# A change to a kernel

A Trainium2 kernel in raw Bass. Each change is traced through the code before it is run; then its result is given, and at the end why.

## The inputs

From the reference program:

~~~python
kernel_name = 'mk_gnn_preln_d4_gnn_r32_91e867'
~~~

The reference program's inputs, by name, type and shape:

~~~text
x: float32 [3125, 96]
src: int32 [100000]
dst: int32 [100000]
edge_attr_32: float32 [100000, 32]
edge_attr_96: float32 [100000, 96]
L1_gnn_W1: float32 [96, 96]
L1_gnn_b1: float32 [96]
L1_gnn_W2: float32 [96, 96]
L1_gnn_b2: float32 [96]
L1_gnn_W3: float32 [96, 96]
L1_gnn_b3: float32 [96]
L2_gnn_W1: float32 [96, 96]
L2_gnn_b1: float32 [96]
L2_gnn_W2: float32 [96, 96]
L2_gnn_b2: float32 [96]
L3_gnn_mW1: float32 [128, 96]
L3_gnn_mb1: float32 [96]
L3_gnn_mW2: float32 [96, 96]
L3_gnn_mb2: float32 [96]
L3_gnn_gW1: float32 [128, 96]
L3_gnn_gb1: float32 [96]
L3_gnn_gW2: float32 [96, 1]
L3_gnn_gb2: float32 [1]
L3_gnn_uW1: float32 [192, 96]
L3_gnn_ub1: float32 [96]
L3_gnn_uW2: float32 [96, 96]
L3_gnn_ub2: float32 [96]
L3_gnn_ln_g: float32 [96]
L3_gnn_ln_b: float32 [96]
~~~

## The kernel

This version passes the check below. Parts that the changes do not touch are left out, as marked.

~~~python
import concourse.bass as bass
from concourse import mybir
from contextlib import ExitStack
N = 3125
D = 96
DE = 32
E = 100000
NP = 125
# ... lines 9 to 14 stand in the diff
NPAIR = ET // 2
CW = N + 3
BANK = 512
HOPS = 10
ALPHA = 0.1
BETA = 0.9
THETA = BETA ** HOPS + ALPHA * sum(BETA ** i for i in range(HOPS))
LIFT = 64.0
EPS = 1e-5
LOADS = 23
FAR = 8192.0
SPAN = 64
RING = 7
LAG = 2
PICKED = 5
FIRST_HALF = 16
EDGES = 4
ON = 2
BY = GT - ON
# ... lines 34 to 37 left out
SLOTS = 3
STEPS = 8191
WIN = 20
NW = -(-N // WIN)
WB = 4
WG = 12
ROUND = 12582912.0
WROW = 28
# ... lines 46 to 51 left out
I32 = mybir.dt.int32
# ... lines 53 to 57 left out
def within(nc, value, most):
    return nc.s_assert_within(value, 0, most, skip_runtime_bounds_check_because=
                              "the tables that the bounds are read from hold it in this range for any edges")
class Chain:
    def __init__(self, engine, sem):
        self.engine, self.sem, self.count = engine, sem, 0
    def __call__(self, instruction):
        self.count += 1
        instruction.then_inc(self.sem, 1)
        self.engine.wait_ge(self.sem, self.count)
# ... lines 68 to 89 left out
class Memory:
    def __init__(self, nc, ctx, stage):
        self.nc, self.ctx, self.stage = nc, ctx, stage
    def sb(self, name, shape, dt):
        return self.ctx.enter_context(self.nc.sbuf_tensor(f"{self.stage}_{name}", shape, dt))
    def ps(self, name, shape, dt):
        return self.ctx.enter_context(self.nc.psum_tensor(f"{self.stage}_{name}", shape, dt))
    def sem(self, name):
        return self.ctx.enter_context(self.nc.semaphore(f"{self.stage}_{name}"))
def count_edges(nc, g, x, src, dst, dst_groups):
    with ExitStack() as ctx:
# ... lines 101 to 111 left out
        wins = work[0:1, 0:2 * (NW // WG + 1) * WROW].bitcast(I32)
        ones = m.sb("ones", [NP, 1], F16)
        low = g["counts"][:, :].bitcast(F32)
        dst_i = low[:, 6000:6000 + ET].bitcast(I32)
# ... lines 116 to 120 left out
        groups_i = low[:NG, 0:1024].bitcast(I32)
# ... lines 122 to 125 left out
        before = low[:, 2600:2728]
# ... lines 127 to 141 left out
        loaded = m.sem("loaded"); made = m.sem("made"); chain = m.sem("chain")
# ... lines 143 to 151 left out
        def slot_parts(of, at):
            slot = within(nc, of.snap(at), BANK)
            return slot, [hot[i][:, bass.ds(slot, WIN * NT)] for i in range(2)], near[:, bass.ds(slot, 256)]
        def windows(of, i, n=WG, lows=False):
            row = wins[0:1, bass.ds(i * WROW, n + 1 + n if lows else n + 1)]
            _, got = nc.values_load_multi_w_load_instructions(
                row, engines=[of], min_val=0, max_val=NW * NPAIR,
                skip_runtime_bounds_check_because="the table is made on the chip from the numbers of pairs")
            return [v & PAIRS for v in got[0:n + 1]], got[n + 1:]
        @block.sync
        def _(sp):
# ... lines 163 to 167 left out
        def _(pool):
            nc.gpsimd.iota(first, [[WIN, NW]], base=0, channel_multiplier=0,
                           allow_small_or_imprecise_dtypes=True).then_inc(made, 1)
            nc.gpsimd.iota(last, [[WIN, NW]], base=WIN - 1, channel_multiplier=0,
                           allow_small_or_imprecise_dtypes=True).then_inc(made, 1)
            nc.gpsimd.iota(tile_no, [[1, GT]], base=0, channel_multiplier=GT,
                           allow_small_or_imprecise_dtypes=True).then_inc(made, 1)
# ... lines 175 to 178 left out
            nc.gpsimd.memset(zeros, 0.0).then_inc(made, 1)
            pool.wait_ge(placed, 4)
            nc.gpsimd.affine_select(out=ident[:, :], in_=ident[:, :], compare_op=ALU.not_equal, fill=1.0,
                                    base=0, pattern=[[-1, 128]], channel_multiplier=1).then_inc(made, 1)
            nc.gpsimd.affine_select(out=before, in_=before, compare_op=ALU.is_gt, fill=0.0,
                                    base=0, pattern=[[1, 128]], channel_multiplier=-1).then_inc(made, 1)
            nc.gpsimd.affine_select(out=starts, in_=starts, compare_op=ALU.is_gt, fill=0.0,
                                    base=0, pattern=[[1, NW + 1]], channel_multiplier=-1).then_inc(made, 1)
            nc.gpsimd.affine_select(out=starts_far, in_=starts_far, compare_op=ALU.is_gt, fill=0.0,
                                    base=-128, pattern=[[1, NW + 1]], channel_multiplier=-1).then_inc(made, 1)
            nc.gpsimd.iota(start_at[:, :], [[-WIN * NT, NW + 2]], base=0, channel_multiplier=0,
                           allow_small_or_imprecise_dtypes=True).then_inc(made, 1)
            nc.gpsimd.iota(iota, [[1, WIN * NT]], base=0, channel_multiplier=0,
                           allow_small_or_imprecise_dtypes=True).then_inc(made, 1)
            nc.gpsimd.iota(pairs2, [[1, 128], [0, 2]], base=0, channel_multiplier=0,
                           allow_small_or_imprecise_dtypes=True).then_inc(made, 1)
        @block.scalar
        def _(act):
# ... lines 197 to 199 left out
            def empty(w, b, wide, end, j=None):
                act.wait_ge(used, end + 2)
                if j is not None:
                    shift_keys(w + 2, j)
                to = g["counts"][0:NP, :].rearrange("p (h w) -> p h w", w=CW)[:, :, bass.ds(w * WIN, wide)]
                got = sums[0:NP, b, 0:WIN * NT].rearrange("p (t h) -> p h t", h=NT)[:, :, 0:wide]
                nc.scalar.activation(to, got, ACT.Copy).then_inc(emptied[b], 1)
# ... lines 207 to 209 left out
            with act.Fori(0, NW // WG) as i:
                bounds, _ = windows(mybir.EngineType.Activation, i)
                for j in range(WG):
                    empty(i * WG + j, j % WB, WIN, bounds[j + 1], j)
            bounds, _ = windows(mybir.EngineType.Activation, NW // WG, NW % WG)
            for j in range(NW % WG):
                w = NW - NW % WG + j
                empty(w, j % WB, min(WIN, N - w * WIN), bounds[j + 1])
# ... lines 218 to 220 left out
        def _(dve):
            link = Chain(dve, chain)
            dve.wait_ge(loaded, 64)
            dve.wait_ge(made, 11)
# ... lines 225 to 236 left out
            numbers = tile_no.unsqueeze(1).to_broadcast(wide)
            link(nc.vector.tensor_tensor(in_hi, in_hi, numbers, ALU.mult))
            link(nc.vector.tensor_scalar(tile_no, tile_no, -(FAR + 1.0), None, ALU.add))
            link(nc.vector.tensor_tensor(in_lo, in_lo, numbers, ALU.mult))
# ... lines 241 to 245 left out
            link(nc.vector.tensor_scalar(strides, strides, 1.0 / SPAN, 0.5 / SPAN - 0.5, ALU.mult, ALU.add))
# ... lines 247 to 263 left out
                link(nc.vector.tensor_reduce(row[:, 0:1], wins_ps[0:n, 256 * a:256 * a + NG], AX, ALU.min))
                link(nc.vector.tensor_reduce(row[:, 1:2], wins_ps[0:n, 256 * a + 128:256 * a + 128 + NG], AX, ALU.max))
                link(nc.vector.tensor_scalar(row[:, 1:2], row[:, 1:2], 1.0, None, ALU.max))
                link(nc.vector.tensor_scalar(row[:, 0:1], row[:, 0:1], FAR, None, ALU.add))
                link(nc.vector.tensor_scalar(row[:, 2:3], row[:, 1:2], -1.0, None, ALU.add))
                link(nc.vector.tensor_tensor(row[:, 0:1], row[:, 0:1], row[:, 2:3], ALU.min))
                link(nc.vector.tensor_tensor(row[:, 1:2], row[:, 1:2], row[:, 0:1], ALU.subtract))
                link(nc.vector.tensor_scalar(row[:, 1:2], row[:, 1:2], 0.5, 0.25, ALU.mult, ALU.add))
                link(nc.vector.tensor_scalar(row[:, 1:2], row[:, 1:2], ROUND, -ROUND, ALU.add, ALU.add))
            dve.sem_inc(spans, 1)
            dve.wait_ge(rows, 1)
            table = wins[:, :].rearrange("a (w k) -> a w k", k=WROW)
            whole, left = NW // WG, NW % WG
            got = wins_ps[0:1, 0:NW + 1]
            low_of = wins_ps[0:1, 160:160 + NW]
            for k in range(WG + 1):
                nc.vector.tensor_copy(table[:, 0:whole, k:k + 1],
                                      got[:, k:k + 1 + WG * (whole - 1)][:, ::WG].unsqueeze(2))
            nc.vector.tensor_copy(table[:, 0:whole, WG + 1:2 * WG + 1],
                                  low_of[:, 0:WG * whole].rearrange("a (w k) -> a w k", k=WG))
            nc.vector.tensor_copy(table[:, whole, 0:left + 1], got[:, WG * whole:NW + 1])
            link(nc.vector.tensor_copy(table[:, whole, left + 1:2 * left + 1], low_of[:, WG * whole:NW]))
            steps = g["steps"][:, :].rearrange("a (n k) -> a n k", k=4)
            bounds = steps_ps[0:1, 0:NG + 1].unsqueeze(2)
            nc.vector.tensor_copy(steps[:, :, 0:1], bounds[:, 0:NG, :])
            nc.vector.tensor_copy(steps[:, :, 1:2], bounds[:, 1:NG + 1, :])
            link(nc.vector.tensor_copy(steps[:, :, 2:3], steps_ps[0:1, 128:128 + NG].unsqueeze(2)))
            nc.vector.memset(g["counts"][:, :].rearrange("p (t w) -> p t w", w=CW)[:, :, N:CW], 0.0).then_inc(tables, 1)
            dve.wait_ge(tables, 1)
            at, tile, upto, turn = (dve.alloc_register(k) for k in ("at", "tile", "upto", "turn"))
            dve.reg_mov(at, 0)
            dve.reg_mov(turn, 1)
            def compare(w, j, begin, end, lo):
                nth = dve.snap(w + 1)
                dve.reg_mov(tile, lo)
                dve.reg_mov(upto, end)
                dve.wait_ge(shifted, nth)
                dve.sem_inc(begun, 1)
                with dve.Fori(begin, upto):
                    dve.wait_ge(used, turn)
                    slot, hots, nears = slot_parts(dve, at)
                    now = within(nc, dve.snap(tile), ET - 1)
                    low = src_n[:, bass.ds(now, 2)].unsqueeze(1).to_broadcast([EP, 128, 2])
                    nc.vector.tensor_tensor(nears.rearrange("p (c i) -> p c i", i=2), pairs2, low, ALU.is_equal)
# ... lines 308 to 315 left out
            with dve.Fori(0, NW // WG) as i:
                bounds, lows = windows(mybir.EngineType.DVE, i, lows=True)
                for j in range(WG):
                    compare(i * WG + j, j, bounds[j], bounds[j + 1], lows[j])
            bounds, lows = windows(mybir.EngineType.DVE, NW // WG, NW % WG, lows=True)
# ... lines 321 to 328 left out
        def _(pe):
# ... lines 330 to 332 left out
            pe.wait_ge(made, 11)
            pe.wait_ge(parts, 1)
            for a, (w0, n) in enumerate(part_w):
                nc.tensor.transpose(wins_ps[0:n, 256 * a:256 * a + NG], lo_part[:, w0:w0 + n], ident[0:NG, 0:NG])
                end = nc.tensor.transpose(wins_ps[0:n, 256 * a + 128:256 * a + 128 + NG], hi_part[:, w0:w0 + n],
                                          ident[0:NG, 0:NG])
            end.then_inc(turned, 1)
            pe.wait_ge(spans, 1)
            def row(to, column, matrix, start=True, stop=True):
                return nc.tensor.matmul(to, column, matrix, start=start, stop=stop)
# ... lines 343 to 353 left out
            def gather(nth, b, begin, end):
                pe.reg_mov(upto, end)
# ... lines 356 to 358 left out
                with pe.Fori(begin, upto):
# ... lines 360 to 368 left out
            with pe.Fori(0, NW // WG) as i:
                bounds, _ = windows(mybir.EngineType.PE, i)
                for j in range(WG):
                    gather(i * (WG // WB) + (j // WB + 1), j % WB, bounds[j], bounds[j + 1])
            bounds, _ = windows(mybir.EngineType.PE, NW // WG, NW % WG)
# ... lines 374 to 377 left out
            for m0 in range(NT):
                for k in range(NT):
                    at = k * CW + m0 * NP
                    end = nc.tensor.matmul(table_ps[:, m0:m0 + 1], g["counts"][0:NP, at:at + 128], ones[:, :],
                                           start=(k == 0), stop=(k == NT - 1))
            end.then_inc(degrees, 1)
def power_iterations(nc, g):
    with ExitStack() as ctx:
# ... lines 386 to 404 left out
        def _(act):
# ... lines 406 to 408 left out
            def highs(seen, to):
                for q, (m0, n) in enumerate(GROUPS):
                    act.wait_ge(value, seen + (q + 1))
                    nc.scalar.activation(half[to][:, m0:m0 + n, 0:D], t[:, m0:m0 + n, :],
# ... lines 413 to 423 left out
        def _(dve):
# ... lines 425 to 454 left out
            def hop(done, to):
                for q, (m0, n) in enumerate(GROUPS):
                    g0 = 4 * ((q + to + 1) % 2)
# ... lines 458 to 466 left out
                    nc.vector.tensor_tensor(half[to][:, m0:m0 + n, D:2 * D], v, half[to][:, m0:m0 + n, 0:D],
# ... lines 468 to 473 left out
            for q, (m0, n) in enumerate(GROUPS):
                g0 = 4 * ((q + 1) % 2)
                v, to = t[:, m0:m0 + n, :], x[:, m0:m0 + n, :]
# ... lines 477 to 481 left out
                link(nc.vector.tensor_tensor(to, to, v, ALU.add))
                normalize_relu(nc, link, root_asked, root_done, dve, to, h[:, m0:m0 + n, :], v,
                               s[:, :, m0:m0 + n], q + 3)
        @block.tensor
        def _(pe):
# ... lines 487 to 509 left out
def transpose_counts(nc, g, stage):
    with ExitStack() as ctx:
# ... lines 512 to 516 left out
        full = m.sem("full"); near_out = m.sem("near_out"); far_out = m.sem("far_out"); made = m.sem("made")
# ... lines 518 to 521 left out
        def _(dve):
            nc.vector.tensor_copy(ident[:, :], g["ident"][0:NP, 0:NP]).then_inc(made, 1)
            for c, (a, b, n) in enumerate(chunks):
                dve.wait_ge(full, c + 1)
                got = near[0:NP, c % 4, 0:512].rearrange("p (n w) -> p n w", w=128)[:, 0:n, 0:NP]
                if a is None:
                    for i in range(n):
                        last = nc.vector.tensor_copy(counts[:, b + i, (b + i) * NP:(b + i + 1) * NP], got[:, i, :])
                else:
                    last = nc.vector.tensor_copy(counts[:, b:b + n, a * NP:(a + 1) * NP], got)
                last.then_inc(near_out, 1)
        @block.scalar
        def _(act):
            for c, (a, b, n) in enumerate(chunks):
                if a is not None:
                    act.wait_ge(full, c + 1)
                    got = far[0:NP, c % 4, 0:512].rearrange("p (n w) -> p n w", w=128)[:, 0:n, 0:NP]
                    to = counts[:, a, b * NP:(b + n) * NP].rearrange("p (n w) -> p n w", w=NP)
                    nc.scalar.activation(to, got, ACT.Copy).then_inc(far_out, 1)
        @block.tensor
        def _(pe):
            pe.wait_ge(made, 1)
            for c, (a, b, n) in enumerate(chunks):
                if c >= 4:
                    pe.wait_ge(near_out, c - 3)
                    pe.wait_ge(far_out, c - 3 if chunks[c - 4][0] is not None else far_chunks)
                if a is not None:
                    far_chunks = c + 1
                for i in range(n):
                    at = 128 * i
                    if a is None:
# ... lines 553 to 560 left out
def convolutions(nc, g, weights, biases):
    with ExitStack() as ctx:
# ... lines 563 to 578 left out
        def _(sp):
# ... lines 580 to 587 left out
        def _(act):
# ... lines 589 to 609 left out
        def _(dve):
# ... lines 611 to 614 left out
            for c in range(3):
                for q, (m0, n) in enumerate(GROUPS):
                    k = c * ngr + q
                    dve.wait_ge(mixed, k + 1)
                    got = sums[0:NP, 2 + q % 2, 0:n * 128].rearrange("p (n w) -> p n w", w=128)[:, :, 0:D]
                    nc.vector.tensor_tensor(t[:, m0:m0 + n, :], got, spread(dinv[:, m0:m0 + n], D),
# ... lines 621 to 628 left out
                for q, (m0, n) in enumerate(GROUPS):
# ... lines 630 to 640 left out
                    else:
                        to = x[:, m0:m0 + n, :]
                        link(nc.vector.tensor_tensor(to, to, v, ALU.add))
                        normalize_relu(nc, link, root_asked, root_done, dve, to, v, t[:, m0:m0 + n, :],
# ... lines 645 to 647 left out
        def _(pe):
            for c in range(3):
# ... lines 650 to 668 left out
                    for i in range(n):
                        last = nc.tensor.transpose(sums[0:D, q % 2, i * 128:i * 128 + NP], h[:, m0 + i, :],
                                                   g["ident"][0:NP, 0:NP])
                    last.then_inc(turned, 1)
                    if q >= 1:
                        mix(q - 1)
                mix(ngr - 1)
                for q, (m0, n) in enumerate(GROUPS):
                    k = c * ngr + q
                    if q >= 2:
                        pe.wait_ge(drained, k - 1)
                    if q == 0:
                        pe.wait_ge(value, (c + 1) * ngr)
                    for i in range(n):
                        for j in range(NT):
                            if q == 0 and i == 0 and j % 4 == 0:
                                pe.wait_ge(split, c * ngr + j // 4 + 1)
                            at = j * CW + (m0 + i) * NP
# ... lines 687 to 697 stand in the diff
    return groups // 2 * PICKED + groups % 2 * 2
class GateInputs:
    def __init__(self, nc, ctx, weights):
        m = Memory(nc, ctx, "pre")
        mw1, mb1, mw2, mb2, gw1, gb1, gw2, gb2, uw1, ub1, uw2, ub2, ln_g, ln_b = weights
        self.mw1, self.gw1 = mw1, gw1
        self.iota = m.sb("iota", [EP, N + SPAN], F32)
        self.dst_f = m.sb("dst_f", [EP, ET], F32)
        self.aggT = m.sb("aggT", [D + 1, N + SPAN], F32)
        space = m.sb("space", [EP, NT * PICKED * EP], F32)
        self.pick = space[0:NP, :].bitcast(F16).rearrange("p (s t e) -> p s t e", s=2, t=NT)
        self.hT = space[0:D, 0:N]
        self.first = space[0:NP, 3136:3136 + 2 * 4 * 2 * D].rearrange("p (i n d) -> p i n d", i=2, n=4)
        self.gated = space[:, 4736:4736 + 2 * GT * D].rearrange("p (i k d) -> p i k d", i=2, k=GT)
        self.t = space[0:NP, 6272:6272 + NT * D].rearrange("p (t d) -> p t d", d=D)
        self.gate_pick = space[0:NP, 8704:8704 + NT * ON * EP].bitcast(F16).rearrange("p (t e) -> p t e", t=NT)
        self.parts = m.sb("parts", [NP, NT, 2 * D], F16)
        self.middle = m.sb("middle", [NP, 1], F32)
        self.node_no = m.sb("node_no", [NP, NT], F32)
        self.w1 = m.sb("w1", [D + DE, 2 * D], F32)
        self.wh = m.sb("wh", [D, 2 * D], F32)
        self.we = m.sb("we", [3 * DE, 2 * D], F32)
        self.b1 = m.sb("b1", [NP, 2 * D], F32)
        self.gw2 = m.sb("gw2", [EP, D], F32)
        self.gb2 = m.sb("gb2", [EP, 1], F32)
        self.mw2 = m.sb("mw2", [D + 1, D], F32)
        self.uh = m.sb("uh", [D, D], F32)
        self.ua = m.sb("ua", [D, D], F32)
        self.ub1 = m.sb("ub1", [D, 1], F32)
        self.uw2 = m.sb("uw2", [D, D], F32)
        self.ub2 = m.sb("ub2", [NP, D], F32)
        self.scale = m.sb("scale", [NP, D], F32)
        self.shift = m.sb("shift", [NP, D], F32)
        self.loaded = m.sem("loaded"); self.agg_cleared = m.sem("agg_cleared")
        self.first_out = m.sem("first_out"); self.first_stored = [m.sem(f"first_stored{i}") for i in range(2)]
        self.table = nc.dram_tensor("first_rows", [N, 2 * D], F32, kind="Internal").ap()
        row = lambda v, n: v.unsqueeze(0).to_broadcast([n, v.shape[0]])
        self.loads = [(self.wh[:, 0:D], mw1[0:D, :]), (self.wh[:, D:2 * D], gw1[0:D, :]),
                      (self.w1[:, 0:D], mw1), (self.w1[:, D:2 * D], gw1),
                      (self.b1[:, 0:D], row(mb1, NP)), (self.b1[:, D:2 * D], row(gb1, NP)),
                      (self.gw2[:, :], row(gw2.rearrange("d a -> (d a)"), EP)), (self.gb2[:, :], row(gb2, EP)),
                      (self.mw2[0:D, :], mw2), (self.mw2[D:D + 1, :], row(mb2, 1)),
                      (self.uh[:, :], uw1[0:D, :]), (self.ua[:, :], uw1[D:2 * D, :]),
                      (self.ub1[:, :], ub1.unsqueeze(1)), (self.uw2[:, :], uw2), (self.ub2[:, :], row(ub2, NP)),
                      (self.scale[:, :], row(ln_g, NP)), (self.shift[:, :], row(ln_b, NP))]
def message_layer(nc, g, src_rows, dst, edges, w1, b1, w2, b2, pre):
    with ExitStack() as ctx:
        m = Memory(nc, ctx, "msg")
        x, h, s = g["x"], g["h"], g["s"]
        table, src_i = g["h_rows"], g["src_i"]
# ... lines 748 to 751 left out
        onehot = m.sb("onehot", [EP, LAG, GT, SPAN], F32)
        src_row = m.sb("src_row", [NP, 2, PICKED * EP], I32)
        src_near = m.sb("src_near", [NP, 2, PICKED * EP], F16)
        aggT = m.sb("aggT", [D, N + SPAN], F32)
# ... lines 756 to 762 left out
        dst_i = both[:, 0:ET].bitcast(I32)
        sums = m.ps("sums", [128, 8, BANK], F32)
        total = [sums[0:D, b, 0:SPAN] for b in range(LAG)]
        got = [sums[:, 2, :].rearrange("p (i w) -> p i w", w=256),
               sums[:, 3:5, :].rearrange("p b (i w) -> p (b i) w", w=256)]
        loaded = m.sem("loaded"); made = m.sem("made"); chain = m.sem("chain")
# ... lines 769 to 783 left out
        def _(sp):
# ... lines 785 to 796 left out
            for group in range(NG):
# ... lines 798 to 806 left out
                if group == RING - 1:
                    for to, frm in pre.loads:
                        sp.dma_start(to, frm).then_inc(pre.loaded, 16)
# ... lines 810 to 814 left out
            tiles = pre.table.rearrange("(t p) d -> p t d", p=NP)
# ... lines 816 to 819 left out
        def _(pool):
            nc.gpsimd.memset(middle[:, :], -MIDDLE).then_inc(numbered, 1)
            nc.gpsimd.iota(node_no[:, :], [[NP, NT]], base=-int(MIDDLE), channel_multiplier=1,
                           allow_small_or_imprecise_dtypes=True).then_inc(numbered, 1)
            nc.gpsimd.iota(iota[:, :], [[1, N + SPAN]], base=0, channel_multiplier=0,
                           allow_small_or_imprecise_dtypes=True).then_inc(made, 1)
            nc.gpsimd.memset(aggT[:, N:N + SPAN], 0.0).then_inc(made, 1)
            pool.wait_ge(g["h_stored"], 16 * len(GROUPS))
            for group in range(NG):
# ... lines 829 to 831 left out
                for k in range(GT - len(picked_tiles(group))):
                    at = group * GT + k
                    nc.gpsimd.indirect_dma_start(
                        out=rows[:, r, k, :], out_offset=None, in_=table,
# ... lines 836 to 839 left out
        def _(act):
# ... lines 841 to 892 left out
        def _(dve):
# ... lines 894 to 908 left out
            dve.wait_ge(made, 2)
# ... lines 910 to 912 left out
            def add_edges(group):
                r, n = group % RING, len(picked_tiles(group))
                k = GT - n
                halves, of_edges = got[group % 2][:, 0:n, :], edge[:, group % EDGES, :, :]
                dve.wait_ge(edge_ready[group % EDGES], 16 * (group // EDGES + 1))
                dve.wait_ge(gathered, tiles_picked(group + 1))
                nc.vector.tensor_tensor(rows[:, r, k:GT, :], halves[:, :, 0:D], of_edges[:, k:GT, :],
                                        ALU.add).then_inc(half_placed, 1)
                by_dma = sum(GT - len(picked_tiles(i)) for i in range(r, group + 1, RING))
                dve.wait_ge(rows_ready[r], 16 * by_dma)
                nc.vector.tensor_tensor(rows[:, r, 0:k, :], rows[:, r, 0:k, :], of_edges[:, 0:k, :],
                                        ALU.add).then_inc(added, 1)
                dve.wait_ge(half_placed, group + 1)
                nc.vector.tensor_tensor(rows[:, r, k:GT, :], rows[:, r, k:GT, :], halves[:, :, D:2 * D],
                                        ALU.add).then_inc(placed, 1)
            def add_total(slot, nth):
                to = aggT[:, bass.ds(within(nc, dve.snap(stretch[slot]), N), SPAN)]
                upto = dve.snap(due[slot])
                dve.wait_ge(step_added, nth)
                dve.wait_ge(step_summed, upto)
# ... lines 933 to 939 stand in the diff
                    dve.reg_mov(stretch[slot], at)
                    dve.reg_mov(due[slot], step + 2)
                    nodes = iota[:, bass.ds(at, SPAN)].unsqueeze(1).to_broadcast([EP, GT, SPAN])
                    targets = dst_f[:, group * GT:(group + 1) * GT].unsqueeze(2).to_broadcast([EP, GT, SPAN])
                    nc.vector.tensor_tensor(onehot[:, slot, :, :], nodes, targets,
                                            ALU.is_equal).then_inc(onehot_ready, 1)
# ... lines 946 to 951 stand in the diff
                dve.reg_mov(stretch[slot], N)
                dve.reg_mov(due[slot], 1)
                link(nc.vector.memset(total[slot], 0.0))
            for group in range(NG):
                add_edges(group)
                steps = make_onehots(group)
                c, part = ((group + 3) // 2, (0, FIRST_HALF)) if group % 2 else (group // 2 + 1, (FIRST_HALF, NT))
                if c < NG // 2:
                    make_picks(c, *part)
            for i in range(LAG):
                add_total((NG + i) % LAG, steps + (1 + i))
            dve.wait_ge(step_added, steps + (1 + LAG))
            dve.sem_inc(all_summed, 1)
            def norm_rows(q):
                m0, n = GROUPS[q]
                v, to = t[:, m0:m0 + n, :], x[:, m0:m0 + n, :]
                dve.wait_ge(mixed, q + 1)
                got = sums[0:NP, 4 + q % 2, 0:n * 128].rearrange("p (n w) -> p n w", w=128)[:, :, 0:D]
                nc.vector.tensor_tensor(v, got, b2_sb[:, :].unsqueeze(1).to_broadcast([NP, n, D]),
# ... lines 971 to 974 left out
                link(nc.vector.tensor_tensor(to, to, v, ALU.add))
                normalize_relu(nc, link, root_asked, root_done, dve, to, h[:, m0:m0 + n, :], v,
                               s[:, :, m0:m0 + n], q + 1)
                dve.sem_inc(normed, 1)
            def bias_first(q):
                m0, n = GROUPS[q]
                dve.wait_ge(first_ready, q + 1)
                if q >= 2:
                    dve.wait_ge(pre.first_stored[q % 2], 16 * (q // 2))
                got = sums[0:NP, 0:2, :].rearrange("p b (a d) -> p (b a) d", d=256)
                nc.vector.tensor_tensor(first[:, q % 2, 0:n, :], got[:, 0:n, 0:2 * D],
                                        pre.b1[:, :].unsqueeze(1).to_broadcast([NP, n, 2 * D]),
                                        ALU.add).then_inc(pre.first_out, 1)
            dve.wait_ge(pre.loaded, 16 * LOADS)
            for turn in range(len(GROUPS) + 3):
                if turn < len(GROUPS):
                    norm_rows(turn)
                if turn >= 3:
# ... lines 993 to 998 stand in the diff
                if q >= 2:
                    pe.wait_ge(turned_out, q - 1)
                for i in range(n):
                    last = nc.tensor.transpose(sums[0:D, 4 + q % 2, i * 128:i * 128 + NP], h[:, m0 + i, :],
                                               g["ident"][0:NP, 0:NP])
                last.then_inc(turned, 1)
            def gather_rows(group):
                c = group // 2
                pe.wait_ge(picked, NT * (c + 1))
                if group >= 2:
                    pe.wait_ge(placed, group - 1)
                for n, (i, k) in enumerate(picked_tiles(group)):
                    for j in range(NT):
                        last = nc.tensor.matmul(got[group % 2][:, n, 0:2 * D], pick[:, c % 2, j, i * EP:(i + 1) * EP],
                                                parts[:, j, :], start=(j == 0), stop=(j == NT - 1))
                    last.then_inc(gathered, 1)
            pe.wait_ge(turned_out, len(GROUPS))
            pe.wait_ge(split, 1)
# ... lines 1017 to 1023 stand in the diff
                    pe.wait_ge(onehot_ready, step + 1)
                    for k in range(GT):
                        last = nc.tensor.matmul(total[group % LAG], rows[:, group % RING, k, :],
                                                onehot[:, group % LAG, k, :],
                                                start=(k == 0), stop=(k == GT - 1))
                    last.then_inc(step_summed, 1)
                if group + 2 < NG:
                    gather_rows(group + 2)
            pe.wait_ge(all_summed, 1)
            pe.wait_ge(pre.loaded, 16 * LOADS)
            def hide(q):
                m0, n = GROUPS[q]
                if q >= 2:
                    pe.wait_ge(hidden_out, q - 1)
                nc.tensor.matmul(sums[0:D, 2 + q % 2, 0:n * NP], w1_sb[:, :], aggT[:, m0 * NP:(m0 + n) * NP],
                                 start=True, stop=True).then_inc(hidden, 1)
            def mix(q):
                pe.wait_ge(hidden_out, q + 1)
# ... lines 1042 to 1077 left out
def gated_layer(nc, g, pre, edges_T, on_edges_T, on_src, out):
    with ExitStack() as ctx:
# ... lines 1080 to 1085 left out
        table, first_stored = pre.table, pre.first_stored
# ... lines 1087 to 1089 left out
        onehot = m.sb("onehot", [EP, LAG, GT, SPAN], F32)
        edge = m.sb("edge", [3 * DE, SLOTS, 2, EP], F32)
        inputs = m.sb("inputs", [D + DE, 2, 2 * ON * EP], F32)
        src_row = m.sb("src_row", [NP, 2, 2 * ON * EP], I32)
# ... lines 1094 to 1104 left out
        total = [sums[0:D + 1, b, 0:SPAN] for b in (3, 4)]
        collected = [sums[0:D, b, :] for b in (5, 6)]
        product = sums[:, 7, 0:ON * 2 * D].rearrange("p (k d) -> p k d", k=ON)
        stored = m.sem("stored"); made = m.sem("made"); chain = m.sem("chain")
# ... lines 1109 to 1126 left out
        def _(sp):
            def load_edges(group):
                to = edge[:, group % SLOTS, :, :].rearrange("p h e -> p (h e)")
                sp.dma_start(to, edges_T[group, :, :]).then_inc(edge_ready[group % SLOTS], 16)
# ... lines 1131 to 1158 left out
        def _(pool):
            nc.gpsimd.memset(passed[:, :, :, D:D + 1], 1.0).then_inc(made, 1)
            nc.gpsimd.memset(ones[:, :], 1.0).then_inc(made, 1)
            nc.gpsimd.memset(bias[:, :, :], 0.0).then_inc(made, 1)
            for i in range(2):
                pool.wait_ge(first_stored[i], 16 * ((len(GROUPS) + 1 - i) // 2))
            for group in range(NG):
# ... lines 1166 to 1168 left out
                for k in range(BY):
                    at = group * GT + k
                    nc.gpsimd.indirect_dma_start(
                        out=rows[:, r, k, :], out_offset=None, in_=table,
# ... lines 1173 to 1180 left out
        def _(act):
# ... lines 1182 to 1238 left out
        def _(dve):
            link = Chain(dve, chain)
            dve.wait_ge(loaded, 16 * LOADS)
            dve.wait_ge(made, 3)
# ... lines 1243 to 1268 left out
            def add_edges(group):
                turn, r = divmod(group, RING)
                dve.wait_ge(rows_ready[r], 16 * BY * (turn + 1))
                dve.wait_ge(edge_mixed, group + 1)
                to = rows[:, r, :, :].rearrange("p (h k) d -> p h k d", h=2)
                products = sums[:, 0:3, 0:4 * D].rearrange("p k (h d) -> p h k d", h=2)
                nc.vector.tensor_tensor(to, to, products, ALU.add).then_inc(added, 1)
            def sum_gates(group):
                values = gated[:, group % 2, :, :]
                dve.wait_ge(gate_in, 2 * (group + 1))
                nc.vector.tensor_tensor(values, values, gw2_sb[:, :].unsqueeze(1).to_broadcast([EP, GT, D]),
                                        ALU.mult).then_inc(weighed, 1)
                dve.wait_ge(weighed, group + 1)
                nc.vector.reduce_sum(gate[:, group % 3, :], values, AX).then_inc(gate_sum, 1)
            def add_total(slot, nth):
                to = aggT[:, bass.ds(within(nc, dve.snap(stretch[slot]), N), SPAN)]
                upto = dve.snap(due[slot])
                dve.wait_ge(step_added, nth)
                dve.wait_ge(step_summed, upto)
                nc.vector.scalar_tensor_tensor(out=to, in0=total[slot], scalar=0.5, in1=to,
                                               op0=ALU.mult, op1=ALU.add).then_inc(step_added, 1)
# ... lines 1290 to 1296 stand in the diff
                    dve.reg_mov(stretch[slot], at)
                    dve.reg_mov(due[slot], step + 2)
                    nodes = iota[:, bass.ds(at, SPAN)].unsqueeze(1).to_broadcast([EP, GT, SPAN])
                    targets = dst_f[:, group * GT:(group + 1) * GT].unsqueeze(2).to_broadcast([EP, GT, SPAN])
                    open_by = gate[:, group % 3, :].unsqueeze(2).to_broadcast([EP, GT, SPAN])
                    hot = onehot[:, slot, :, :]
                    nc.vector.tensor_tensor(hot, nodes, targets, ALU.is_equal).then_inc(onehot_made, 1)
                    dve.wait_ge(onehot_made, step + 1)
                    nc.vector.scalar_tensor_tensor(out=hot, in0=open_by, scalar=1.0, in1=hot,
# ... lines 1306 to 1311 stand in the diff
            for slot in range(LAG):
                dve.reg_mov(stretch[slot], N)
                dve.reg_mov(due[slot], 1)
                link(nc.vector.memset(total[slot], 0.0))
            make_picks(1, 0)
            make_picks(1, 1)
            for turn in range(NG + 2):
                if turn < NG:
                    add_edges(turn)
                if 0 < turn <= NG:
                    sum_gates(turn - 1)
                if turn > 1:
                    steps = make_onehots(turn - 2)
                if (turn + 4) // 2 < NG // 2:
                    make_picks((turn + 4) // 2, turn % 2)
            for i in range(LAG):
                add_total((NG + i) % LAG, steps + (1 + i))
            dve.wait_ge(step_added, steps + (1 + LAG))
            dve.sem_inc(all_summed, 1)
# ... lines 1331 to 1333 left out
            total_of, var, root, inv, tmp = (s[:, i, :] for i in range(5))
            for q, (m0, n) in enumerate(GROUPS):
                v, d, sq = (a[:, m0:m0 + n, :] for a in (t, h, square))
                dve.wait_ge(mixed, q + 1)
                got = sums[0:NP, 2 + q % 2, 0:n * 128].rearrange("p (n w) -> p n w", w=128)[:, :, 0:D]
                nc.vector.tensor_tensor(v, got, v, ALU.add).then_inc(mixed_out, 1)
                dve.wait_ge(mixed_out, q + 1)
                link(nc.vector.reduce_sum(total_of[:, m0:m0 + n], v, AX))
                link(nc.vector.scalar_tensor_tensor(out=d, in0=spread(total_of[:, m0:m0 + n], D), scalar=-1.0 / D,
                                                    in1=v, op0=ALU.mult, op1=ALU.add))
                link(nc.vector.tensor_tensor(sq, d, d, ALU.mult))
                link(nc.vector.reduce_sum(var[:, m0:m0 + n], sq, AX))
            link(nc.vector.tensor_scalar(var, var, 1.0 / D, EPS, ALU.mult, ALU.add))
            inverse_root(nc, link, root_asked, root_done, dve, var, root, inv, tmp, 1)
            for m0, m1 in CHUNKS:
                d, wide = h[:, m0:m1, :], [NP, m1 - m0, D]
                link(nc.vector.tensor_tensor(d, d, spread(inv[:, m0:m1], D), ALU.mult))
                link(nc.vector.tensor_tensor(d, d, scale_sb[:, :].unsqueeze(1).to_broadcast(wide), ALU.mult))
# ... lines 1352 to 1357 stand in the diff
            nc.tensor.transpose(sums[0:D, 6, 0:D + 1], mw2_sb[:, :], g["ident"][0:D + 1, 0:D + 1]).then_inc(joined, 1)
            pe.wait_ge(joined_out, 1)
            nc.tensor.matmul(sums[0:D + 1, 7, 0:D], mw2T[:, :], ua[:, :], start=True, stop=True).then_inc(joined, 1)
            def mix_edges(group):
                pe.wait_ge(edge_ready[group % SLOTS], 16 * (group // SLOTS + 1))
                if group:
                    pe.wait_ge(added, group)
                for half in range(2):
                    for k in range(3):
                        at = slice(DE * k, DE * (k + 1))
                        last = nc.tensor.matmul(sums[:, k, 2 * D * half:2 * D * (half + 1)],
                                                edge[at, group % SLOTS, half, :], we[at, :], start=True, stop=True)
                last.then_inc(edge_mixed, 1)
            def collect(c, part):
                pe.wait_ge(picked, NT * c + (CUT, NT)[part])
                if c >= 2:
                    pe.wait_ge(collected_out, c - 1)
                for j in range(*((0, CUT), (CUT, NT))[part]):
                    for i in range(2):
                        last = nc.tensor.matmul(collected[c % 2], parts[:, j, i * D:(i + 1) * D], pick[:, j, :],
                                                start=(j == 0 and i == 0), stop=(j == NT - 1 and i == 1))
                last.then_inc(gathered, 1)
            def mix_inputs(group):
                c = group // 2
                pe.wait_ge(collected_out, c + 1)
                pe.wait_ge(on_edge_ready[c % 2], 16 * (c // 2 + 1))
                if group:
                    pe.wait_ge(on_used, group)
                nc.tensor.matmul(product, ones[:, :], bias[:, :, :], start=True, stop=False)
                for i in range(ON):
                    at = (group % 2 * ON + i) * EP
                    last = nc.tensor.matmul(product[:, i, :], inputs[:, c % 2, at:at + EP], w1[:, :],
# ... lines 1390 to 1396 stand in the diff
                    pe.wait_ge(onehot_ready, step + 1)
                    for k in range(GT):
                        last = nc.tensor.matmul(total[group % LAG], passed[:, group % KEPT, k, :],
                                                onehot[:, group % LAG, k, :],
                                                start=(k == 0), stop=(k == GT - 1))
                    last.then_inc(step_summed, 1)
            mix_edges(0)
            pe.wait_ge(joined_out, 2)
            pe.wait_ge(split, 1)
            collect(0, 0)
            collect(0, 1)
            pe.wait_ge(bias_set, 1)
            mix_inputs(0)
            collect(1, 0)
            for turn in range(NG + 2):
                if turn + 1 < NG:
                    mix_edges(turn + 1)
                if (turn + 3) // 2 < NG // 2:
# ... lines 1415 to 1427 left out
                                 start=False, stop=True).then_inc(hidden, 1)
            hide(0)
            for q, (m0, n) in enumerate(GROUPS):
                if q + 1 < len(GROUPS):
                    hide(q + 1)
                pe.wait_ge(hidden_out, q + 1)
                if q >= 2:
                    pe.wait_ge(mixed_out, q - 1)
                for i in range(n):
                    last = nc.tensor.matmul(sums[0:NP, 2 + q % 2, i * 128:i * 128 + D],
                                            hid[:, q % 2, i * NP:(i + 1) * NP], uw2_sb[:, :], start=True, stop=True)
                last.then_inc(mixed, 1)
def build(nc, x, src, src_rows, on_src, dst, dst_groups, weights, biases, edges_96, edges_32, on_edges_32, l2, l3,
          out, probe=None):
    with ExitStack() as ctx:
        m = Memory(nc, ctx, "all")
        g = {}
        g["x"] = m.sb("x", [NP, NT, D], F32)
        g["h"] = m.sb("h", [NP, NT, D], F32)
        g["s"] = m.sb("s", [NP, 5, NT], F32)
        g["ident"] = m.sb("ident", [128, 128], F32)
        g["steps"] = m.sb("steps", [1, NG * 4], I32)
        g["src_i"] = m.sb("src_i", [EP, ET], I32)
        g["h_rows"] = nc.dram_tensor("h_rows", [N, D], F32, kind="Internal").ap()
        g["h_stored"] = m.sem("h_stored")
        with ExitStack() as dense:
            m = Memory(nc, dense, "dense")
            g["counts"] = m.sb("counts", [128, NT * CW], F16)
            g["work"] = m.sb("work", [128, 2 * NT * 2 * D], F16)
            g["work32"] = g["work"][:, :].bitcast(F32)
            g["indeg"] = m.sb("indeg", [NP, NT], F32)
            count_edges(nc, g, x, src, dst, dst_groups)
            if probe: probe(nc, g, 0)
            with nc.sbuf_tensor("dense_t", [NP, NT, D], F32) as t:
                g["t"] = t
                transpose_counts(nc, g, "turn")
                power_iterations(nc, g)
                if probe: probe(nc, g, 1)
                transpose_counts(nc, g, "back")
                convolutions(nc, g, weights, biases)
                if probe: probe(nc, g, 2)
        pre = GateInputs(nc, ctx, l3)
        message_layer(nc, g, src_rows, dst, edges_96, *l2, pre)
# ... lines 1471 to 1476 left out
def kernel(**inputs):
    import numpy as np
    import concourse.bacc as bacc
    from concourse.bass_utils import run_bass_kernel_spmd
# ... lines 1481 to 1483 left out
    src, dst = padded(inputs["src"], 0), padded(inputs["dst"], N)
# ... lines 1485 to 1505 left out
    out = nc.dram_tensor("out", (N, D), F32, kind="ExternalOutput").ap()
# ... lines 1507 to 1511 left out
~~~

## The check

Each version is built for the chip and then run in the instruction-level simulator with its race detector on. The run must end, and the outputs must be finite and agree with the reference within bounds. A version can fail by a data race, a semaphore race, a deadlock, NaN or inf, wrong values, a read of memory that it has not written, or a refusal by the build. The simulator fills memory that was never written with NaN and refuses most reads of bytes that still belong to an earlier tile.

## Change 1, to the kernel above

~~~diff
--- before.py
+++ after.py
@@ -9,6 +9,7 @@
 NT = N // NP
 EP = 128
 GT = 8
+AT_ONCE = 4
 NG = 98
 ET = NG * GT
 SUB = 4
@@ -687,11 +688,17 @@
                             last = nc.tensor.matmul(sums[:, 4 * (q % 2) + i, 0:3 * D], counts[0:NP, at:at + 128],
                                                     parts[:, j, :], start=(j == 0), stop=(j == NT - 1))
                     last.then_inc(summed, 1)
-def group_steps(nc, g, of, group):
-    _, (begin, end, base) = nc.values_load_multi_w_load_instructions(
-        g["steps"][0:1, group * 4:group * 4 + 3], engines=[of], min_val=0, max_val=NG * (N // SPAN + 1),
-        skip_runtime_bounds_check_because="the table is made on the chip from node numbers up to N")
-    return begin & STEPS, end & STEPS, base
+class GroupSteps:
+    def __init__(self, nc, g, of):
+        self.nc, self.g, self.of, self.got = nc, g, of, []
+    def __call__(self, group):
+        if group % AT_ONCE == 0:
+            end = min(group + AT_ONCE, NG) * 4 - 1
+            _, self.got = self.nc.values_load_multi_w_load_instructions(
+                self.g["steps"][0:1, group * 4:end], engines=[self.of], min_val=0, max_val=NG * (N // SPAN + 1),
+                skip_runtime_bounds_check_because="the table is made on the chip from node numbers up to N")
+        begin, end, base = self.got[group % AT_ONCE * 4:group % AT_ONCE * 4 + 3]
+        return begin & STEPS, end & STEPS, base
 def picked_tiles(group):
     return [(0, GT - 2), (1, GT - 1)] if group % 2 == 0 else [(2, GT - 3), (3, GT - 2), (4, GT - 1)]
 def tiles_picked(groups):
@@ -933,7 +940,7 @@
                 nc.vector.tensor_tensor(to, to, total[slot], ALU.add).then_inc(step_added, 1)
             def make_onehots(group):
                 slot = group % LAG
-                begin, end, base = group_steps(nc, g, mybir.EngineType.DVE, group)
+                begin, end, base = steps_of(group)
                 with dve.Fori(begin, end) as step:
                     add_total(slot, step + 1)
                     at = within(nc, base + (step - begin) * SPAN, N)
@@ -946,6 +953,7 @@
                 if group >= LAG:
                     dve.sem_inc(rows_free, 1)
                 return end
+            steps_of = GroupSteps(nc, g, mybir.EngineType.DVE)
             stretch = [dve.alloc_register(f"msg_stretch{i}") for i in range(LAG)]
             due = [dve.alloc_register(f"msg_due{i}") for i in range(LAG)]
             for slot in range(LAG):
@@ -993,6 +1001,7 @@
                     bias_first(turn - 3)
         @block.tensor
         def _(pe):
+            steps_of = GroupSteps(nc, g, mybir.EngineType.PE)
             pe.sem_inc(step_summed, 1)
             pe.sem_inc(step_added, 1)
             for q, (m0, n) in enumerate(GROUPS):
@@ -1017,7 +1026,7 @@
             gather_rows(0)
             gather_rows(1)
             for group in range(NG):
-                begin, end, _ = group_steps(nc, g, mybir.EngineType.PE, group)
+                begin, end, _ = steps_of(group)
                 pe.wait_ge(sent, group + 1)
                 with pe.Fori(begin, end) as step:
                     pe.wait_ge(step_added, step + 2)
@@ -1290,7 +1299,7 @@
             def make_onehots(group):
                 slot = group % LAG
                 dve.wait_ge(gate_out, group + 1)
-                begin, end, base = group_steps(nc, g, mybir.EngineType.DVE, group)
+                begin, end, base = steps_of(group)
                 with dve.Fori(begin, end) as step:
                     add_total(slot, step + 1)
                     at = within(nc, base + (step - begin) * SPAN, N)
@@ -1306,6 +1315,7 @@
                                                    op0=ALU.add, op1=ALU.mult).then_inc(onehot_ready, 1)
                 dve.sem_inc(group_done, 1)
                 return end
+            steps_of = GroupSteps(nc, g, mybir.EngineType.DVE)
             stretch = [dve.alloc_register(f"stretch{i}") for i in range(LAG)]
             due = [dve.alloc_register(f"due{i}") for i in range(LAG)]
             dve.wait_ge(joined_out, 2)
@@ -1352,6 +1362,7 @@
                 nc.vector.tensor_tensor(x[:, m0:m1, :], x[:, m0:m1, :], d, ALU.add).then_inc(written, 1)
         @block.tensor
         def _(pe):
+            steps_of = GroupSteps(nc, g, mybir.EngineType.PE)
             pe.sem_inc(step_summed, 1)
             pe.sem_inc(step_added, 1)
             pe.wait_ge(loaded, 16 * LOADS)
@@ -1390,7 +1401,7 @@
                                             start=False, stop=(i == ON - 1))
                 last.then_inc(on_mixed, 1)
             def sum_messages(group):
-                begin, end, _ = group_steps(nc, g, mybir.EngineType.PE, group)
+                begin, end, _ = steps_of(group)
                 pe.wait_ge(rows_used, group + 1)
                 with pe.Fori(begin, end) as step:
                     pe.wait_ge(step_added, step + 2)
~~~

### Trace

1. The diff, hunk by hunk.
- Constants: adds `AT_ONCE = 4`.
- `group_steps` becomes the class `GroupSteps`. It loads `g["steps"][0:1, group * 4:end]` once every four groups, keeps the values in `self.got`, and slices three values per call. It touches the SBUF tensor `steps` ([1, 392] int32) and engine registers.
- `message_layer`, DVE, `make_onehots`: the call becomes `steps_of(group)`.
- `message_layer`, DVE: `steps_of` is created before the `stretch` and `due` registers.
- `message_layer`, PE: `steps_of` is created at the top of the block.
- `message_layer`, PE loop: the call becomes `steps_of(group)`.
- `gated_layer`, DVE, `make_onehots`: the same call change.
- `gated_layer`, DVE: `steps_of` is created.
- `gated_layer`, PE: `steps_of` is created.
- `gated_layer`, PE, `sum_messages`: the same call change.
No semaphore, PSUM bank or tensor shape is added or removed.

2. Who writes `steps`. It is allocated as `g["steps"] = m.sb("steps", [1, NG * 4], I32)`, which is 392 words. In `count_edges` it is viewed as `steps = g["steps"][:, :].rearrange("a (n k) -> a n k", k=4)`, so word 4n + k belongs to group n, field k. The printed writes are three:
- `nc.vector.tensor_copy(steps[:, :, 0:1], bounds[:, 0:NG, :])`
- `nc.vector.tensor_copy(steps[:, :, 1:2], bounds[:, 1:NG + 1, :])`
- `link(nc.vector.tensor_copy(steps[:, :, 2:3], steps_ps[0:1, 128:128 + NG].unsqueeze(2)))`
These fill fields 0, 1 and 2 of all 98 groups. Field 3, words 3, 7, 11, ..., 391, has no writer among these lines. The view `steps` is made directly above them and the next printed line is the memset of `g["counts"]`, so the block that fills the table is printed whole.

3. The old read against those writes. `g["steps"][0:1, group * 4:group * 4 + 3]` gives words 0 to 2 for group 0, 4 to 6 for group 1, 196 to 198 for group 49 and 388 to 390 for group 97. Every word read had k in {0, 1, 2}. The passing version therefore had no need of field 3, and its passing says nothing about that field.

4. The new read, by hand. `end = min(group + AT_ONCE, NG) * 4 - 1`.
- Group 0: end = 4 · 4 − 1 = 15, slice 0:15, words 0 to 14.
- Group 4: end = 8 · 4 − 1 = 31, slice 16:31, words 16 to 30.
- Group 48: end = 52 · 4 − 1 = 207, slice 192:207.
- Group 96: end = min(100, 98) · 4 − 1 = 391, slice 384:391, seven words.
The highest word is 390, below 392, so the access stays in bounds. The `- 1` trims only the fourth word of the last group in each batch.

5. Does the new slice cover words without a writer? For group 0 it holds words 3, 7 and 11. For group 4 it holds 19, 23 and 27, for group 48 words 195, 199 and 203, and for group 96 word 387. All of these have k = 3. The slice is contiguous, and `values_load_multi_w_load_instructions` is handed the whole of it: 15 values come back into `self.got`, as the stride-4 indexing in `__call__` requires. The load thus reads 12 bytes per full batch that step 2 found unwritten. `steps` is allocated in the outer `Memory(nc, ctx, "all")` before `count_edges`, and no printed line clears it. Parts of `count_edges` are left out; the printed lines contain no memset and no DMA into `g["steps"]`. The finding is a read of unwritten SBUF, from the first batch on.

6. Comparison with `windows`, which uses the same load with up to 25 values. Its rows have `WROW = 28` words. It reads `n + 1 + n` words, 25 for n = 12. The copies write `k:k + 1` for k = 0 to 12 and `WG + 1:2 * WG + 1`, words 13 to 24. For the last row, NW = 157, whole = 13, left = 1: it reads 3 words, and `0:left + 1` and `left + 1:2 * left + 1` write words 0 to 2. That load stops exactly at the written words, so it gives no example of such a load passing over a gap. It does show 25 values in one call on DVE, and 13 on PE with `lows=False`.

7. Are the values that are used the right ones? `self.got[group % AT_ONCE * 4:group % AT_ONCE * 4 + 3]`: group 1 takes entries 4:7, words 4 to 6; group 3 takes 12:15, words 12 to 14, the last three of fifteen; group 50 takes 8:11 of the batch from 192, words 200 to 202 = 50 · 4 onward; group 97 takes 4:7 of seven entries, words 388 to 390. Each matches the old slice. Entries 3, 7 and 11 are never used, so the fill pattern does not reach a loop bound, an address or an output. NaN and wrong values have no path here.

8. Call order. The cache is valid only if groups arrive as 0, 1, 2, and so on. In `message_layer` both engines run `for group in range(NG)`. In `gated_layer` DVE calls `make_onehots(turn - 2)` for turn = 2 to 99, groups 0 to 97 in order. The calls of `sum_messages` are among the lines left out. Each engine and each layer has its own object, and each `steps_of` is bound before the first call of the closure that names it.

9. Ordering of the loads. A load now happens up to three groups earlier than before. The table is written only in `count_edges`, three stages before `message_layer`, and group 0's load stands where it stood. Later loads move no earlier than that first one. The waits `pe.wait_ge(sent, group + 1)`, `dve.wait_ge(gate_out, group + 1)` and `pe.wait_ge(rows_used, group + 1)` are untouched, and no increment moves. No race or cycle arises from the shift.

10. Registers. Up to 15 loaded values are now live on an engine in place of 3, across up to four `Fori` loops, beside the four `stretch` and `due` registers on DVE. `windows` holds 25 on DVE across twelve loops with four named registers, which is the larger demand. On PE the 15 exceed the 13 of `windows` by two. How many registers a sequencer has, the Trainium skill does not say. A refusal by the build is possible but no printed line shows it.

11. Weighing. Bounds, indexing, call order and synchronisation close in steps 4, 7, 8 and 9. The register question of step 10 is only a possibility. The read of step 5 is certain on every schedule: the first call `steps_of(0)` in `message_layer`, on PE or DVE, loads words 0 to 14 of `steps`, and words 3, 7 and 11 have no printed writer. The check lists a read of unwritten memory as a failure whether or not the value is used. A pass would need a writer of field 3 in unprinted lines, or a register load that goes unchecked. The forecast is a failure at that first batched load, as a read of memory never written.

Verdict before the run: it reads memory that it has not written, or goes out of bounds (chance of passing: 27 in 100).

### Result

The version read memory that it had not written, or went out of bounds.

~~~text
RuntimeError: Attempt to read data for sbuf tensor all_steps (id: 10) accessed memory that's partially uninitialized
~~~

## Trying a fix

Step 5 of the trace found this fault. The tensor `all_steps` in the message is `g["steps"]`, and "partially uninitialized" fits field 3, the fourth word of each group. The repair tried here gives that field a writer while keeping the batched load.

~~~diff
--- before.py
+++ after.py
@@ -289,4 +289,5 @@
             nc.vector.tensor_copy(steps[:, :, 0:1], bounds[:, 0:NG, :])
             nc.vector.tensor_copy(steps[:, :, 1:2], bounds[:, 1:NG + 1, :])
+            nc.vector.tensor_copy(steps[:, :, 3:4], bounds[:, 1:NG + 1, :])
             link(nc.vector.tensor_copy(steps[:, :, 2:3], steps_ps[0:1, 128:128 + NG].unsqueeze(2)))
             nc.vector.memset(g["counts"][:, :].rearrange("p (t w) -> p t w", w=CW)[:, :, N:CW], 0.0).then_inc(tables, 1)
~~~

The new copy fills words 3, 7, up to 391 from the bounds that field 1 already takes, so every batched slice is written. It precedes the `link` that covers its neighbours, overlaps none of their words and moves no semaphore count. The value lies in the loads' range and is never used. The remaining risk is a second fault in a later batch or layer, which seems small because the failing version was already running. Chance of passing: 93 in 100.

The patched version passed the check.

The run confirms that one more copy in `count_edges` is enough for the batched loads to pass; the patched version was not run on a chip. Field 3 now has a writer in all 98 groups, so the batched read covers written words only. That satisfies the check and nothing more: no used value changes, and the program computes what the failing version computes. It adds no wait or increment, and all of the change stays. It costs one extra DVE copy into words whose values no loop uses. `windows` needs no mending, because its slices hold written words only.

## Why change 1 failed

The rule comes from the check: a register load such as this one is refused if any byte that it covers was never written, whether or not the value is used. Before the change the slice `group * 4:group * 4 + 3` protected the loads, because it stopped short of the unwritten word. The code indicates that only the checker objects: `self.got` entries 3, 7 and 11 are never unpacked, so on a chip they would reach no bound or address (not run).

The trace in hindsight. Step 5 decided it, setting the slice 0:15 against the three writers of step 2; its word numbers recount correctly. Step 9 has one false count, "three stages before `message_layer`": four stage calls stand between, `transpose_counts` twice, `power_iterations` and `convolutions`. Step 5 could not see the left-out parts of `count_edges`, where a writer of field 3 might have stood; the message confirms that there was none. It also settles that this load is checked (step 11). The run started, so the build accepted 15 values per load, closing step 10. Step 8 could not see the calls of `sum_messages`; the patched version passes in the simulator with no change to them.

To carry over. When several small loads from a table are merged into one contiguous load, list every word the merged slice spans and find its writer; padding words between records, which the small loads skipped, are now read.
